# A change to a kernel

A Trainium2 kernel in Tile for eight cores. Each change is traced through the code before it is run; then its result is given, and at the end why.

## The inputs

From the reference program:

~~~python
kernel_name = 'mk_seq_preln_d1_jaxref_r4_c34ff3'
~~~

The reference program's inputs, by name, type and shape, before any split over the cores:

~~~text
L0_attn_x: bfloat16 [16, 512, 256]
L0_attn_Wq: bfloat16 [1024, 256]
L0_attn_Wk: bfloat16 [1024, 256]
L0_attn_Wv: bfloat16 [1024, 256]
L0_attn_wq_conv: bfloat16 [1024, 1, 4]
L0_attn_wk_conv: bfloat16 [1024, 1, 4]
L0_attn_wv_conv: bfloat16 [1024, 1, 4]
L0_attn_Wfa: bfloat16 [128, 256]
L0_attn_Wfb: bfloat16 [1024, 128]
L0_attn_Wb: bfloat16 [8, 256]
L0_attn_Wga: bfloat16 [128, 256]
L0_attn_Wgb: bfloat16 [1024, 128]
L0_attn_A_log: bfloat16 [8]
L0_attn_dt_bias: bfloat16 [8, 128]
L0_attn_o_norm_w: bfloat16 [128]
L0_attn_Wo: bfloat16 [256, 1024]
L0_ffn_gate_w: bfloat16 [8, 256]
L0_ffn_wg: bfloat16 [8, 128, 256]
L0_ffn_wu: bfloat16 [8, 128, 256]
L0_ffn_wd: bfloat16 [8, 256, 128]
L0_ffn_sg: bfloat16 [128, 256]
L0_ffn_su: bfloat16 [128, 256]
L0_ffn_sd: bfloat16 [256, 128]
~~~

## The kernel

This version passes the check below.

~~~python
import ml_dtypes
import numpy as np
import concourse.bass as bass
from concourse import mybir
BF = mybir.dt.bfloat16
F32 = mybir.dt.float32
AF = mybir.ActivationFunctionType
ALU = mybir.AluOpType
NLEV = 5
LEVS = (1, 2, 4, 8, 16)
C = 32
def input_shard_spec():
    return {"L0_attn_x": (("core_a", "core_b", "hbm"), None, None)}
def _maps():
    m = np.zeros((128, 7, 128), np.float32)
    for i in range(128):
        c, li = divmod(i, C)
        for l, s in enumerate(LEVS):
            mid = li // (2 * s) * (2 * s) + s
            ts = range(mid, li + 1) if li >= mid else range(li + 1, mid)
            for t in ts:
                m[c * C + t, l, i] = 1
        for t in range(li + 1, C):
            m[c * C + t, 5, i] = 1
        for t in range(0, li + 1):
            m[c * C + t, 6, i] = 1
    return m.reshape(128, 896)
def _mask():
    m = np.zeros((128, 192), np.float32)
    for p in range(128):
        j = p % C
        for l, s in enumerate(LEVS):
            for n in range(16):
                if j // (2 * s) == n // s and j % (2 * s) < s:
                    m[p, l * 32 + n] = 1
                    m[p, l * 32 + 16 + n] = 1
        m[p, 160 + j] = 1
    return m
def kernel(tc, ins, outs):
    nc = tc.nc
    I = {k[3:]: v for k, v in ins.items()}
    out = outs[0]
    PE, ACT, DVE, POOL, SP = nc.tensor, nc.scalar, nc.vector, nc.gpsimd, nc.sync
    def const(name, arr, dt=ml_dtypes.bfloat16):
        return nc.inline_tensor(np.ascontiguousarray(arr.astype(dt)), name=name)
    sel = np.zeros((128, 8, 128), np.float32)
    for e in range(8):
        sel[e, e, :] = 1
    cM = const("c_maps", _maps())
    cMask = const("c_mask", _mask())
    cI = const("c_ident", np.eye(128))
    cIf = const("c_identf", np.eye(128), np.float32)
    tin = np.zeros((2, 64, 16, 32), np.float32)
    for par in range(2):
        for mu in range(16):
            tin[par, :, mu, 2 * mu + par] = 1
    cT = const("c_tinit", tin.reshape(128, 16, 32), np.float32)
    cSel = const("c_sel", sel.reshape(128, 1024))
    from contextlib import ExitStack
    with ExitStack() as es:
        pool = lambda name, bufs=1, **k: es.enter_context(tc.sbuf_pool(name=name, bufs=bufs, **k))
        P = pool("persist")
        pmm = es.enter_context(tc.psum_pool(name="pmm", bufs=2))
        pab = es.enter_context(tc.psum_pool(name="pab", bufs=2))
        prec = es.enter_context(tc.psum_pool(name="prec", bufs=2))
        pst = es.enter_context(tc.psum_pool(name="pst", bufs=2))
        dram = es.enter_context(tc.tile_pool(name="dr", bufs=1, space=bass.MemoryType.DRAM))
        small = pool("small", 4)
        pkq = pool("kq", 3)
        praw = pool("raw", 3)
        pg = pool("g", 4)
        pE = pool("E", 2)
        phat = pool("hat", 2)
        ppc = pool("pieces", 1)
        pkqe = pool("kqe", 8)
        pvT = pool("vT", 8)
        pkT = pool("kT", 1)
        pLB = pool("LB", 1)
        pds = pool("ds", 1)
        pgrp = pool("grp", 2)
        pT = pool("T", 1)
        pS = pool("S", 2)
        prw = pool("rw", 3)
        po = pool("o", 1)
        pog = pool("og", 1)
        ident = P.tile([128, 128], BF, name="ident")
        SP.dma_start(out=ident[:], in_=cI[:, :])
        ones = P.tile([128, 1], BF, name="ones")
        DVE.memset(ones[:], 1.0)
        mhalf = P.tile([128, 32], F32, name="mhalf")
        DVE.memset(mhalf[:], -0.5)
        xnT = P.tile([128, 2, 2, 515], BF, name="xnT")
        DVE.memset(xnT[:, :, :, 0:3], 0.0)
        WT = P.tile([128, 3, 8, 2, 128], BF, name="WT")
        dg = P.tile([128, 3, 8, 4, 128], BF, name="dg")
        wc = P.tile([128, 3, 8, 4], BF, name="wc")
        maps = P.tile([128, 896], BF, name="maps")
        mask = P.tile([128, 192], BF, name="mask")
        identf = P.tile([128, 128], F32, name="identf")
        selt = P.tile([128, 8, 128], BF, name="selt")
        WgbT = P.tile([128, 8, 128], BF, name="WgbT")
        alog = P.tile([128, 8], F32, name="alog")
        alb = P.tile([128, 8], BF, name="alb")
        negA = P.tile([128, 8], F32, name="negA")
        gT = P.tile([128, 1024], BF, name="gT")
        kblk = P.tile([128, 16, 4, 128], BF, name="kblk")
        Tblk = P.tile([128, 16, 128], BF, name="Tblk")
        Bblk = P.tile([128, 16, 128], BF, name="Bblk")
        for t in (Tblk, Bblk, kblk):
            POOL.memset(t[:], 0.0)
        WoT = P.tile([128, 8, 256], BF, name="WoT")
        wguT = P.tile([128, 9, 2, 2, 128], BF, name="wguT")
        wdT = P.tile([128, 9, 256], BF, name="wdT")
        gwT = P.tile([128, 2, 8], BF, name="gwT")
        cwpad = P.tile([128, 2, 128], BF, name="cwpad")
        DVE.memset(cwpad[:], 0.0)
        onw = P.tile([128, 1], BF, name="onw")
        onh = P.tile([128, 1], F32, name="onh")
        early = ExitStack()
        epool = lambda name, bufs=1: early.enter_context(tc.sbuf_pool(name=name, bufs=bufs))
        xnp = epool("xn", 4)
        pea = epool("ea", 1)
        dtb = pea.tile([128, 512], BF, name="dtb")
        WfaT = pea.tile([128, 2, 128], BF, name="WfaT")
        WgaT = pea.tile([128, 2, 128], BF, name="WgaT")
        WbT = pea.tile([128, 2, 8], BF, name="WbT")
        WfbT = pea.tile([128, 8, 128], BF, name="WfbT")
        aT = pea.tile([128, 1024], BF, name="aT")
        pxs = epool("xs", 1)
        psp = epool("sp", 1)
        xs = pxs.tile([128, 8, 256], BF, name="xs")
        xv = I["attn_x"][:, :, :].rearrange("b (q t) d -> t b q d", t=128)
        for b in range(2):
            SP.dma_start(out=xs[:, b * 4:b * 4 + 4], in_=xv[:, b])
        stg = epool("stg", 2)
        wnat = []
        for i, (n, cn) in enumerate((("Wk", "wk_conv"), ("Wq", "wq_conv"), ("Wv", "wv_conv"))):
            SP.dma_start(out=wc[:, i], in_=I["attn_" + cn][:, :, :].rearrange("(h c) o k -> c h (o k)", c=128))
        def load_w(i):
            n = ("Wk", "Wq", "Wv")[i]
            t = phat.tile([128, 8, 256], BF, name="hat")
            SP.dma_start(out=t[:], in_=I["attn_" + n][:, :].rearrange("(h c) d -> c h d", c=128))
            wnat.append(t)
        load_w(0)
        load_w(1)
        def rsq(o, i, n):
            POOL.tensor_tensor(out=o, in0=i, in1=mhalf[:, 0:n], op=ALU.pow)
        def layernorm(src, dst, n):
            st = small.tile([128, 2, 6], F32, name="bnst")
            mv = small.tile([128, 2, 2], F32, name="bnmv")
            rs = small.tile([128, 2], F32, name="bnrs")
            for i in range(n):
                DVE.bn_stats(out=st[:, i], in_=src[i])
                DVE.bn_aggr(out=mv[:, i], in_=st[:, i])
            DVE.tensor_scalar_add(out=rs[:, 0:n], in0=mv[:, 0:n, 1], scalar1=1e-5)
            rr = small.tile([128, 2], F32, name="bnrr")
            rsq(rr[:, 0:n], rs[:, 0:n], n)
            for i in range(n):
                DVE.tensor_scalar(out=dst[i], in0=src[i], scalar1=mv[:, i, 0:1], scalar2=rr[:, i:i + 1],
                                  op0=ALU.subtract, op1=ALU.mult)
        for q in range(4):
            xn = [xnp.tile([128, 256], BF, name="xn") for _ in range(2)]
            layernorm([xs[:, b * 4 + q, :] for b in range(2)], [t[:] for t in xn], 2)
            ps = pmm.tile([128, 2, 2, 128], BF, name="mm")
            for b in range(2):
                for hf in range(2):
                    PE.transpose(ps[:, hf, b], xn[b][:, hf * 128:(hf + 1) * 128], ident[:])
            ACT.copy(out=xnT[:, :, :, 3 + q * 128:131 + q * 128], in_=ps[:])
        def wprep(i, g):
            ps = pmm.tile([128, 4, 2, 128], BF, name="mm")
            for h in range(4):
                for hf in range(2):
                    PE.transpose(ps[:, h, hf], wnat[i][:, g * 4 + h, hf * 128:(hf + 1) * 128], ident[:])
            ACT.copy(out=WT[:, i, g * 4:g * 4 + 4], in_=ps[:])
            for h in range(g * 4, g * 4 + 4):
                for k in range(4):
                    DVE.tensor_scalar(out=dg[:, i, h, k], in0=ident[:], scalar1=wc[:, i, h, k:k + 1], scalar2=0.5,
                                      op0=ALU.mult, op1=ALU.mult)
        def load_T(dst, src_ap, rows, cols, p=None):
            t = (p or stg).tile([128, 256], BF, name="stg")
            SP.dma_start(out=t[0:rows, 0:cols], in_=src_ap)
            nb = cols // 128
            ps = pmm.tile([128, 2, 128], BF, name="mm")
            for j in range(nb):
                PE.transpose(ps[:, j, 0:rows], t[0:rows, j * 128:(j + 1) * 128], ident[0:rows, 0:rows])
            ACT.copy(out=dst, in_=ps[:, 0:nb, 0:rows])
        bD = dram.tile([4, 16, 4, 32], F32, name="bD")
        def lowrank():
            load_T(WfaT[:], I["attn_Wfa"][:, :], 128, 256)
            load_T(WgaT[:], I["attn_Wga"][:, :], 128, 256)
            load_T(WbT[:], I["attn_Wb"][:, :], 8, 256)
            for n, dst in (("Wfb", WfbT), ("Wgb", WgbT)):
                t = pkqe.tile([128, 8, 128], BF, name="kqe")
                SP.dma_start(out=t[:], in_=I["attn_" + n][:, :].rearrange("(h c) r -> c h r", c=128))
                ps = pmm.tile([128, 8, 128], BF, name="mm")
                for h in range(8):
                    PE.transpose(ps[:, h], t[:, h], ident[:])
                ACT.copy(out=dst[:], in_=ps[:])
            DVE.memset(dtb[:], 0.0)
            SP.dma_start(out=dtb[0:2, :], in_=I["attn_dt_bias"][:, :].rearrange("(o h) d -> o (h d)", o=2))
            SP.dma_start(out=alb[:], in_=I["attn_A_log"][:].rearrange("(o h) -> o h", o=1).to_broadcast([128, 8]))
            SP.dma_start(out=selt[:], in_=cSel[:, :].rearrange("p (e m) -> p e m", e=8))
            SP.dma_start(out=maps[:], in_=cM[:, :])
            SP.dma_start(out=mask[:], in_=cMask[:, :])
            SP.dma_start(out=identf[:], in_=cIf[:, :])
            ACT.activation(out=alog[:], in_=alb[:], func=AF.Exp)
            DVE.tensor_scalar(out=negA[:], in0=alog[:], scalar1=1e30, scalar2=-1.0, op0=ALU.min, op1=ALU.mult)
            for dst, w in ((aT, WfaT), (gT, WgaT)):
                for b in range(2):
                    ps = pmm.tile([128, 512], F32, name="mm")
                    for hf in range(2):
                        PE.matmul(ps[:], w[:, hf], xnT[:, hf, b, 3:515], start=hf == 0, stop=hf == 1)
                    ACT.copy(out=dst[:, b * 512:(b + 1) * 512], in_=ps[:])
            for b in range(2):
                brow = pT.tile([8, 512], F32, name="T")
                ps = pmm.tile([128, 512], F32, name="mm")
                for hf in range(2):
                    PE.matmul(ps[0:8], WbT[:, hf], xnT[:, hf, b, 3:515], start=hf == 0, stop=hf == 1)
                ACT.activation(out=brow[:], in_=ps[0:8], func=AF.Tanh, scale=0.5)
                DVE.tensor_scalar(out=brow[:], in0=brow[:], scalar1=0.5, scalar2=0.5, op0=ALU.mult, op1=ALU.add)
                for g in range(2):
                    SP.dma_start(out=bD[b * 2 + g].rearrange("x h t -> h x t"),
                                 in_=brow[g * 4:(g + 1) * 4].rearrange("h (x t) -> h x t", t=32))
        kqs = {}
        LAST = [None]
        def conv(q, i, h, dst):
            ps = pmm.tile([128, 2, 131], F32, name="mm")
            for hf in range(2):
                PE.matmul(ps[:], WT[:, i, h, hf], xnT[:, hf, :, q * 128:q * 128 + 131], start=hf == 0, stop=hf == 1)
            raw = praw.tile([128, 2, 131], BF, name="raw")
            ACT.copy(out=raw[:], in_=ps[:])
            ps = pmm.tile([128, 2, 128], F32, name="mm")
            for k in range(4):
                LAST[0] = PE.matmul(ps[:], dg[:, i, h, k], raw[:, :, k:k + 128], start=k == 0, stop=k == 3)
            th = praw.tile([128, 256], F32, name="th", bufs=2)
            ACT.activation(out=th[:], in_=ps[:].rearrange("p b t -> p (b t)"), func=AF.Tanh)
            DVE.scalar_tensor_tensor(out=dst.rearrange("p (x h t) -> p x h t", h=4, t=32)[:, :, h % 4],
                                     in0=th[:].rearrange("p (x t) -> p x t", t=32), scalar=1.0,
                                     in1=ps[:].rearrange("p b (c t) -> p (b c) t", t=32), op0=ALU.add, op1=ALU.mult)
        def proj(q):
            for g in range(2):
                kq = pkq.tile([128, 2, 2, 512], BF, name="kq")
                kqs[q, g] = kq
                for i in range(2):
                    if q == 0 and g == 0:
                        wprep(i, 0)
                        wprep(i, 1)
                        if i == 0:
                            load_w(2)
                    for h in range(g * 4, g * 4 + 4):
                        conv(q, i, h, kq[:, i].rearrange("p b x -> p (b x)"))
        def projv(q):
            vT = [None] * 4
            for g in range(2):
                v = pkq.tile([128, 2, 512], BF, name="v", bufs=1)
                if q == 0 and g == 0:
                    wprep(2, 0)
                    wprep(2, 1)
                for h in range(g * 4, g * 4 + 4):
                    conv(q, 2, h, v[:].rearrange("p b x -> p (b x)"))
                for b in range(2):
                    ps = pmm.tile([128, 4, 128], F32, name="mm")
                    for c in range(4):
                        PE.matmul(ps[:, c], v[:, b, c * 128:(c + 1) * 128], ident[:], start=True, stop=True)
                    t = pvT.tile([128, 4, 128], BF, name="vT")
                    ACT.copy(out=t[:], in_=ps[:])
                    vT[b * 2 + g] = t
            return vT
        gD = dram.tile([4, 4, 128, 512], BF, name="gD")
        def decay(q):
            for u in range(4):
                b, g = divmod(u, 2)
                ps = pab.tile([128, 512], F32, name="ab")
                PE.matmul(ps[:], aT[:, b * 512 + q * 128:b * 512 + (q + 1) * 128],
                          WfbT[:, g * 4:(g + 1) * 4].rearrange("p h c -> p (h c)"), start=True, stop=False)
                PE.matmul(ps[:], selt[:, g], dtb[:], start=False, stop=True)
                gt = pg.tile([128, 4, 128], BF, name="g")
                sp = psp.tile([128, 4, 128], F32, name="sp")
                ACT.activation(out=sp[:].rearrange("p h c -> p (h c)"), in_=ps[:], func=AF.Softplus)
                POOL.tensor_tensor(out=gt[:], in0=sp[:], in1=negA[:, g * 4:g * 4 + 4].unsqueeze(2).to_broadcast([128, 4, 128]),
                                   op=ALU.mult)
                SP.dma_start(out=gD[q, u], in_=gt[:].rearrange("p h c -> p (h c)"))
        def front(q):
            G = {}
            gs = [None] * 4
            for u in (0, 2, 1, 3):
                gs[u] = pg.tile([128, 4, 128], BF, name="g")
                SP.dma_start(out=gs[u][:].rearrange("p h c -> p (h c)"), in_=gD[q, u])
            decs = pgrp.tile([128, 16, 4], F32, name="decs")
            Lc = pLB.tile([128, 16, 32], BF, name="Lc")
            Bc = pLB.tile([128, 16, 32], BF, name="Bc")
            POOL.memset(Lc[:], 0.0)
            nneg = pgrp.tile([128, 16], F32, name="nneg")
            npos = pgrp.tile([128, 16], F32, name="npos")
            qterm = pgrp.tile([128, 16], F32, name="qterm")
            G.update(decs=decs, nneg=nneg, qterm=qterm)
            nps = pab.tile([128, 2, 4, 4], F32, name="ab")
            for g in range(2):
                sq = phat.tile([128, 2, 8, 128], BF, name="hat")
                f = kqs[q, g][:].rearrange("p i b x -> p (i b x)")
                POOL.tensor_tensor(out=sq[:].rearrange("p i c x -> p (i c x)"), in0=f, in1=f, op=ALU.mult)
                for i in range(2):
                    for b in range(2):
                        for c in range(4):
                            PE.matmul(nps[:, i, b * 2 + g, c:c + 1], sq[:, i, b * 4 + c], ones[:], start=True, stop=True)
            nps = nps[:].rearrange("p i u c -> p (i u c)")
            kin = small.tile([128, 16], F32, name="kin")
            DVE.tensor_scalar(out=kin[:], in0=nps[:, 0:16], scalar1=1 / 128, scalar2=1e-6, op0=ALU.mult, op1=ALU.add)
            DVE.tensor_scalar(out=qterm[:], in0=nps[:, 16:32], scalar1=0.16384 / 128, scalar2=1.6384e-7, op0=ALU.mult, op1=ALU.add)
            kinv = small.tile([128, 16], F32, name="kinv")
            rsq(kinv[:], kin[:], 16)
            DVE.tensor_scalar_mul(out=nneg[:], in0=kinv[:], scalar1=-(128.0 ** -0.5))
            DVE.tensor_scalar_mul(out=npos[:], in0=kinv[:], scalar1=128.0 ** -0.5)
            ps = pab.tile([16, 128], F32, name="ab")
            PE.transpose(ps[:], npos[:], identf[:])
            nT = pds.tile([16, 128], F32, name="nT")
            DVE.tensor_copy(out=nT[:], in_=ps[:])
            nD = dram.tile([16, 4, 32], F32, name=f"nD{q}")
            SP.dma_start(out=nD[:].rearrange("c h t -> c (h t)"), in_=nT[:])
            nP = pds.tile([128, 32], F32, name="nP")
            bP = pds.tile([128, 32], F32, name="bP")
            for par in range(2):
                SP.dma_start(out=nP[par * 64:par * 64 + 64], in_=nD[:].rearrange("c h t -> (c h) t"))
                for u in range(4):
                    SP.dma_start(out=bP[par * 64 + u * 16:par * 64 + u * 16 + 16], in_=bD[u, q * 4:q * 4 + 4].rearrange("c h t -> (c h) t"))
            dl = pds.tile([128, 32], F32, name="dl")
            gm = pds.tile([128, 32], F32, name="gm")
            DVE.tensor_tensor(out=dl[:], in0=nP[:], in1=bP[:], op=ALU.mult)
            DVE.tensor_tensor(out=gm[:], in0=nP[:], in1=dl[:], op=ALU.mult)
            T = pT.tile([128, 16, 32], F32, name="T")
            SP.dma_start(out=T[:], in_=cT[:, :, :])
            kT = pkT.tile([128, 16, 128], BF, name="kT")
            G["kqe"] = [None] * 4
            for u in (0, 2, 1, 3):
                b, g = divmod(u, 2)
                cs = slice(u * 4, u * 4 + 4)
                kqe = pkqe.tile([128, 2, 4, 4, 32], BF, name="kqe")
                G["kqe"][u] = kqe
                kqef = kqe[:].rearrange("p k c h t -> p k (c h t)")
                ke = praw.tile([128, 512], BF, name="ke", bufs=1)
                pieces = ppc.tile([128, 4, 192], BF, name="pieces")
                for c2 in range(2):
                    xs2 = slice(c2 * 256, c2 * 256 + 256)
                    E = pE.tile([128, 7, 2, 4, 32], BF, name="E")
                    for h in range(4):
                        ps = pab.tile([128, 7, 64], F32, name="ab")
                        PE.matmul(ps[:], gs[u][:, h], maps[:].rearrange("p (m i) -> p m i", i=128)[:, :, c2 * 64:c2 * 64 + 64], start=True, stop=True)
                        ACT.activation(out=E[:, :, :, h], in_=ps[:].rearrange("p m (c t) -> p m c t", t=32), func=AF.Exp)
                    hat = phat.tile([128, 2, 5, 256], BF, name="hat")
                    src = kqs[q, g][:, :, b, xs2]
                    Ef = E[:].rearrange("p m c h t -> p m (c h t)")
                    for k in range(2):
                        DVE.tensor_tensor(out=hat[:, k], in0=Ef[:, 0:5], in1=src[:, k:k + 1].to_broadcast([128, 5, 256]), op=ALU.mult)
                    POOL.tensor_tensor(out=ke[:, xs2], in0=Ef[:, 5], in1=src[:, 0], op=ALU.mult)
                    POOL.tensor_tensor(out=kqef[:, :, xs2], in0=Ef[:, 6:7].to_broadcast([128, 2, 256]), in1=src, op=ALU.mult)
                    POOL.tensor_copy(out=decs[:, u * 4 + c2 * 2:u * 4 + c2 * 2 + 2], in_=E[:, 6, :, :, 31])
                    ab = pab.tile([128, 2, 192], F32, name="ab")
                    for cc in range(2):
                        for h in range(4):
                            o = ab[32 * h:32 * h + 32, cc]
                            x0 = cc * 128 + h * 32
                            for l, s in enumerate(LEVS):
                                rhs = hat[:, :, l, x0:x0 + 32].rearrange("p k (n two s) -> p k n two s", two=2, s=s)[:, :, :, 1, :]
                                PE.matmul(o[:, l * 32:l * 32 + 32], hat[:, 0, l, x0:x0 + 32], rhs, start=True, stop=True)
                            PE.matmul(o[:, 160:192], src[:, 0, x0:x0 + 32], src[:, 1, x0:x0 + 32], start=True, stop=True)
                    DVE.tensor_tensor(out=pieces[:, c2 * 2:c2 * 2 + 2], in0=ab[:],
                                      in1=mask[:].unsqueeze(1).to_broadcast([128, 2, 192]), op=ALU.mult)
                Lb, Bb = Lc[:, cs], Bc[:, cs]
                POOL.tensor_copy(out=Bb, in_=pieces[:, :, 160:192])
                for l, s in enumerate(LEVS):
                    for k, (eng, t) in enumerate(((DVE, Lb), (POOL, Bb))):
                        o = t.rearrange("p c (n two s) -> p c n two s", two=2, s=s)[:, :, :, 1, :]
                        i = pieces[:, :, l * 32 + k * 16:l * 32 + k * 16 + 16].rearrange("p c (n s) -> p c n s", s=s)
                        eng.tensor_tensor(out=o, in0=o, in1=i, op=ALU.add)
                ps = pab.tile([128, 4, 128], F32, name="ab")
                for c in range(4):
                    PE.matmul(ps[:, c], ke[:, c * 128:(c + 1) * 128], ident[:], start=True, stop=True)
                ACT.copy(out=kT[:, cs], in_=ps[:])
            aD = dram.tile([16, 128, 32], BF, name=f"aD{q}")
            SP.dma_start(out=aD[:].rearrange("c p i -> p c i"), in_=Lc[:])
            Bk = Bblk
            for h in range(4):
                hs = slice(32 * h, 32 * h + 32)
                ACT.dma_start(out=kblk[hs, :, h], in_=kT[hs])
                POOL.dma_start(out=Bk[hs, :, hs], in_=Bc[hs])
            G.update(gm=gm, dl=dl, T=T, aD=aD)
            return G
        def subst(q, G):
            gm, dl, T, aD = G["gm"], G["dl"], G["T"], G["aD"]
            Lp = pds.tile([128, 32, 32], BF, name="Lp")
            for par in range(2):
                SP.dma_start(out=Lp[par * 64:par * 64 + 64], in_=aD[:].rearrange("c (h j) i -> (c h) j i", h=4))
            POOL.tensor_tensor(out=Lp[:], in0=Lp[:], in1=gm[:].unsqueeze(1).to_broadcast([128, 32, 32]), op=ALU.mult)
            for j in range(31):
                n = 31 - j
                a = j // 2 + 1
                tmp = pds.tile([128, 160], F32, name="tmp")
                tv = tmp[:, 0:a * n].rearrange("p (m i) -> p m i", i=n)
                POOL.tensor_tensor(out=tv, in0=Lp[:, j:j + 1, j + 1:].to_broadcast([128, a, n]),
                                  in1=T[:, 0:a, j:j + 1].to_broadcast([128, a, n]), op=ALU.mult)
                POOL.tensor_tensor(out=T[:, 0:a, j + 1:], in0=T[:, 0:a, j + 1:], in1=tv, op=ALU.subtract)
            T2 = pds.tile([128, 16, 32], BF, name="T2")
            tD = dram.tile([16, 4, 32, 32], BF, name=f"tD{q}")
            for par in range(2):
                ph = slice(par * 64, par * 64 + 64)
                d = dl[ph].rearrange("p (m two) -> p two m", two=2)[:, par]
                POOL.tensor_tensor(out=T2[ph], in0=T[ph], in1=d.unsqueeze(2).to_broadcast([64, 16, 32]), op=ALU.mult)
                SP.dma_start(out=tD[:].rearrange("c h (m two) i -> two (c h) m i", two=2)[par], in_=T2[ph])
            for h in range(4):
                hs = slice(32 * h, 32 * h + 32)
                SP.dma_start(out=Tblk[hs, :, hs], in_=tD[:, h].rearrange("c m i -> m c i"))
        OG = {}
        S = [None] * 4
        def chain(q, G):
            oS = [po.tile([128, 4, 128], BF, name=f"oS{u}") for u in range(4)]
            ss = [po.tile([128, 4], F32, name=f"ss{u}") for u in range(4)]
            Bk = Bblk
            for c in range(4):
                for u in range(4):
                    b, g = divmod(u, 2)
                    cc = u * 4 + c
                    kqe = G["kqe"][u]
                    first = q == 0 and c == 0
                    last = q == 3 and c == 3
                    R = G["vT"][u][:, c]
                    pwo = prec.tile([128, 3, 128], F32, name="rec")
                    if not first:
                        for h in range(4):
                            PE.matmul(pwo[32 * h:32 * h + 32, 0], kqe[:, 0, c, h], S[u][:, h], start=True, stop=True)
                        Rt = prw.tile([128, 128], BF, name="R")
                        DVE.scalar_tensor_tensor(out=Rt[:], in0=pwo[:, 0], scalar=G["nneg"][:, cc:cc + 1], in1=R, op0=ALU.mult, op1=ALU.add)
                        R = Rt[:]
                    PE.matmul(pwo[:, 1], Tblk[:, cc], R, start=True, stop=True)
                    W = prw.tile([128, 128], BF, name="W")
                    ACT.copy(out=W[:], in_=pwo[:, 1])
                    o = pwo[:, 2]
                    if not first:
                        for h in range(4):
                            PE.matmul(pwo[32 * h:32 * h + 32, 2], kqe[:, 1, c, h], S[u][:, h], start=True, stop=False, skip_group_check=True)
                    PE.matmul(o, Bk[:, cc], W[:], start=first, stop=True, skip_group_check=True)
                    if not last:
                        st = pst.tile([128, 4, 128], F32, name="st")
                        for h in range(4):
                            PE.matmul(st[:, h], kblk[:, cc, h], W[:], start=True, stop=True)
                        Sn = pS.tile([128, 4, 128], BF, name=f"S{u}")
                        if not first:
                            for h in range(4):
                                DVE.scalar_tensor_tensor(out=Sn[:, h], in0=S[u][:, h], scalar=G["decs"][:, cc, h:h + 1], in1=st[:, h],
                                                         op0=ALU.mult, op1=ALU.add)
                        else:
                            DVE.tensor_copy(out=Sn[:], in_=st[:])
                        S[u] = Sn
                    ACT.copy(out=oS[u][:, c], in_=o)
                    sqd = prw.tile([128, 128], BF, name="sqd")
                    ACT.activation(out=sqd[:], in_=o, func=AF.Square, accum_out=ss[u][:, c:c + 1])
            for u in range(4):
                b, g = divmod(u, 2)
                r0 = small.tile([128, 4], F32, name="r0")
                DVE.scalar_tensor_tensor(out=r0[:], in0=ss[u][:], scalar=1 / 128, in1=G["qterm"][:, u * 4:u * 4 + 4], op0=ALU.mult, op1=ALU.add)
                r = small.tile([128, 4], F32, name="r1")
                rsq(r[:], r0[:], 4)
                on = po.tile([128, 4, 128], BF, name="on")
                for k in range(4):
                    ACT.activation(out=on[:, k], in_=oS[u][:, k], func=AF.Copy, scale=r[:, k:k + 1])
                gp = prec.tile([128, 4, 128], F32, name="rec")
                tok = slice(b * 512 + q * 128, b * 512 + (q + 1) * 128)
                for h in range(4):
                    PE.matmul(gp[:, h], WgbT[:, g * 4 + h], gT[:, tok], start=True, stop=True)
                gt = po.tile([128, 512], BF, name="gt")
                ACT.activation(out=gt[:], in_=gp[:].rearrange("p h t -> p (h t)"), func=AF.Tanh, scale=0.5)
                oT = prec.tile([128, 4, 4, 32], F32, name="rec")
                for k in range(4):
                    PE.matmul(oT[:, :, k], on[:, k], ident[:], start=True, stop=True)
                og = pog.tile([128, 4, 128], BF, name=f"og{u}")
                DVE.scalar_tensor_tensor(out=og[:].rearrange("p h t -> p (h t)"), in0=gt[:], scalar=1.0,
                                         in1=oT[:].rearrange("p h c t -> p (h c t)"), op0=ALU.add, op1=ALU.mult)
                OG[q, u] = og
        def prep_ffn():
            SP.dma_start(out=onw[:], in_=I["attn_o_norm_w"][:].rearrange("(v o) -> v o", o=1))
            DVE.tensor_scalar_mul(out=onh[:], in0=onw[:], scalar1=0.5)
            wo = pkT.tile([128, 2, 1024], BF, name="kT")
            SP.dma_start(out=wo[:], in_=I["attn_Wo"][:, :].rearrange("(m o) c -> o m c", o=128))
            for h4 in range(2):
                ps = pmm.tile([128, 4, 256], BF, name="mm")
                for h in range(4):
                    for m in range(2):
                        PE.transpose(ps[:, h, m * 128:(m + 1) * 128], wo[:, m, (h4 * 4 + h) * 128:(h4 * 4 + h + 1) * 128], ident[:])
                ACT.activation(out=WoT[:, h4 * 4:h4 * 4 + 4], in_=ps[:], func=AF.Copy, scale=onh[:])
            load_T(gwT[:], I["ffn_gate_w"][:, :], 8, 256)
            wgu, wd = {}, {}
            for e0, e1 in ((0, 5), (5, 9)):
                t = phat.tile([128, e1 - e0, 2, 256], BF, name="hat")
                for z, (n, sn) in enumerate((("wg", "sg"), ("wu", "su"))):
                    n8 = min(e1, 8) - e0
                    SP.dma_start(out=t[:, 0:n8, z], in_=I["ffn_" + n][e0:e0 + n8].rearrange("e f d -> f e d"))
                    if e1 == 9:
                        SP.dma_start(out=t[:, n8, z], in_=I["ffn_" + sn][:, :])
                for e in range(e0, e1):
                    wgu[e] = t[:, e - e0]
            for e0, e1 in ((0, 6), (6, 9)):
                t = pE.tile([128, e1 - e0, 2, 128], BF, name="E")
                for e in range(e0, e1):
                    SP.dma_start(out=t[:, e - e0], in_=(I["ffn_wd"][e] if e < 8 else I["ffn_sd"][:, :]).rearrange("(m p) f -> p m f", p=128))
                    wd[e] = t[:, e - e0]
            for e in range(9):
                ps = pmm.tile([128, 6, 128], BF, name="mm")
                for z in range(2):
                    for hf in range(2):
                        PE.transpose(ps[:, z * 2 + hf], wgu[e][:, z, hf * 128:(hf + 1) * 128], ident[:])
                for m in range(2):
                    PE.transpose(ps[:, 4 + m], wd[e][:, m], ident[:])
                ACT.copy(out=wguT[:, e].rearrange("p z f c -> p (z f c)"), in_=ps[:, 0:4].rearrange("p a c -> p (a c)"))
                ACT.activation(out=wdT[:, e], in_=ps[:, 4:6].rearrange("p a c -> p (a c)"), func=AF.Copy, scale=0.5)
        def final(q):
            x1 = pf.tile([128, 2, 256], F32, name="x1")
            xr = pf.tile([128, 2, 256], BF, name="xr")
            SP.dma_start(out=xr[:], in_=I["attn_x"][:, q * 128:(q + 1) * 128, :].rearrange("b t d -> t b d"))
            for b in range(2):
                tt = b * 4 + q
                ps = pmm.tile([128, 256], F32, name="mm")
                for hh in range(8):
                    PE.matmul(ps[:], OG[q, b * 2 + hh // 4][:, hh % 4], WoT[:, hh], start=hh == 0, stop=hh == 7)
                DVE.tensor_tensor(out=x1[:, b], in0=ps[:], in1=xr[:, b], op=ALU.add)
            xn = pf.tile([128, 2, 256], BF, name="xn2")
            layernorm([x1[:, b] for b in range(2)], [xn[:, b] for b in range(2)], 2)
            ps = pmm.tile([128, 2, 2, 128], BF, name="mm")
            for b in range(2):
                for hf in range(2):
                    PE.transpose(ps[:, hf, b], xn[:, b, hf * 128:(hf + 1) * 128], ident[:])
            xT = pf.tile([128, 2, 256], BF, name="xT")
            ACT.copy(out=xT[:], in_=ps[:].rearrange("p f b t -> p f (b t)"))
            cwT = pf.tile([128, 256], BF, name="cwT")
            pc = pmm.tile([128, 256], BF, name="mm")
            for b in range(2):
                lg = pmm.tile([128, 8], F32, name="mm")
                for hf in range(2):
                    PE.matmul(lg[:], xT[:, hf, b * 128:(b + 1) * 128], gwT[:, hf], start=hf == 0, stop=hf == 1)
                m8 = small.tile([128, 8], F32, name="m8")
                DVE.max(out=m8[:], in_=lg[:])
                nm = small.tile([128, 1], F32, name="nm")
                DVE.tensor_scalar_mul(out=nm[:], in0=m8[:, 0:1], scalar1=-1.0)
                ex = small.tile([128, 8], F32, name="ex")
                sm = small.tile([128, 1], F32, name="sm")
                ACT.activation(out=ex[:], in_=lg[:], func=AF.Exp, bias=nm[:], accum_out=sm[:])
                rs = small.tile([128, 1], F32, name="rs")
                DVE.reciprocal(out=rs[:], in_=sm[:])
                DVE.scalar_tensor_tensor(out=ex[:], in0=lg[:], scalar=m8[:, 1:2], in1=ex[:], op0=ALU.is_ge, op1=ALU.mult)
                DVE.tensor_scalar_mul(out=cwpad[:, b, 0:8], in0=ex[:], scalar1=rs[:])
                PE.transpose(pc[:, b * 128:(b + 1) * 128], cwpad[:, b], ident[:])
            DVE.tensor_copy(out=cwT[:], in_=pc[:])
            hh = pf.tile([128, 9, 256], BF, name="hh", bufs=1)
            for e in range(9):
                ps = pmm.tile([128, 2, 256], F32, name="mm")
                for z in range(2):
                    for hf in range(2):
                        PE.matmul(ps[:, z], wguT[:, e, z, hf], xT[:, hf], start=hf == 0, stop=hf == 1)
                th = pf.tile([128, 256], F32, name="th2")
                ACT.activation(out=th[:], in_=ps[:, 0], func=AF.Tanh, scale=0.5)
                s = pf.tile([128, 256], F32, name="s", bufs=1)
                DVE.scalar_tensor_tensor(out=s[:], in0=th[:], scalar=1.0, in1=ps[:, 0], op0=ALU.add, op1=ALU.mult)
                if e < 8:
                    s2 = pf.tile([128, 256], BF, name="s2")
                    cw = pmm.tile([128, 256], F32, name="mm")
                    PE.matmul(cw[:], selt[:, e], cwT[:], start=True, stop=True)
                    DVE.tensor_tensor(out=s2[:], in0=cw[:], in1=s[:], op=ALU.mult)
                    s = s2
                DVE.tensor_tensor(out=hh[:, e], in0=ps[:, 1], in1=s[:], op=ALU.mult)
            fin = pf.tile([128, 2, 256], BF, name="fin")
            for b in range(2):
                y = pmm.tile([128, 256], F32, name="mm")
                for e in range(9):
                    LAST[0] = PE.matmul(y[:], hh[:, e, b * 128:(b + 1) * 128], wdT[:, e], start=e == 0, stop=e == 8)
                DVE.tensor_tensor(out=fin[:, b], in0=y[:], in1=x1[:, b], op=ALU.add)
            every = dram.tile([128, 8, 512], BF, name=f"every{q}")
            mine = dram.tile([128, 512], BF, name=f"mine{q}")
            SP.dma_start(out=mine[:], in_=fin[:].rearrange("p b d -> p (b d)"))
            with tc.collective(replica_groups=[list(range(8))], shared_outs=[every[:]], sems=1) as cc:
                (recv,) = cc.sems
                inc = cc.remote_dma_broadcast_einops(every[:], mine[:], remote_sem=recv, repeat="R p f -> S p R f")
                cc.wait_inc(recv, inc, acquire=[every[:]])
            ov = out[:, q * 128:(q + 1) * 128, :].rearrange("(r b) t d -> b t r d", b=2)
            for b in range(2):
                SP.dma_start(out=ov[b], in_=every[:, :, b * 256:(b + 1) * 256])
        lowrank()
        for q in range(4):
            decay(q)
        proj(0)
        prep_ffn()
        G = front(0)
        G["vT"] = projv(0)
        early.close()
        pf = pool("ffn", 1, reuse_waits="tile")
        subst(0, G)
        proj(1)
        for q in range(4):
            if q:
                subst(q, G)
                if q < 3:
                    proj(q + 1)
                final(q - 1)
            with tc.issue_after(LAST[0].ins):
                chain(q, G)
            if q < 3:
                G = front(q + 1)
                G["vT"] = projv(q + 1)
        final(3)
~~~

## The check

Each version is built for the chip and then run in the instruction-level simulator with its race detector on. The run must end, and the outputs must be finite and agree with the reference within bounds. A version can fail by a data race, a semaphore race, a deadlock, NaN or inf, wrong values, a read of memory that it has not written, or a refusal by the build. The simulator fills memory that was never written with NaN and refuses most reads of bytes that still belong to an earlier tile. Tile gives a tile its slot at its first write; tiles of one tag take their slots in the order in which the code first writes them, while other ready work may be reordered; a deadlock over slots is found when the kernel is built. The race detector takes semaphore waits and drains, with what follows from them, as order. Queue order serves between TensorE's matmuls and transposes, except in the row-tile case below; on another engine it does not order a compute instruction's write after an earlier compute instruction's read, whatever the distance. It also counts as data races, when nothing orders them, two engines on one PSUM bank and 32-partition quadrant, reads included; two matmuls from different row tiles of one tiling mode into one bank and quadrant; and two Pool instructions in which different Q7 cores both read or both write the same 16 partitions, the cores being counted from each operand's start partition. A wait on an engine's compute instruction covers its earlier compute instructions. Most reads of SBUF or PSUM bytes last written under another tensor's name are refused, padding included.

## Change 1, to the kernel above

~~~diff
--- before.py
+++ after.py
@@ -71,7 +71,7 @@
         pg = pool("g", 4)
         pE = pool("E", 2)
         phat = pool("hat", 2)
-        ppc = pool("pieces", 1)
+        ppc = pool("pieces", 2)
         pkqe = pool("kqe", 8)
         pvT = pool("vT", 8)
         pkT = pool("kT", 1)
@@ -127,12 +127,10 @@
         WfbT = pea.tile([128, 8, 128], BF, name="WfbT")
         aT = pea.tile([128, 1024], BF, name="aT")
         pxs = epool("xs", 1)
-        psp = epool("sp", 1)
         xs = pxs.tile([128, 8, 256], BF, name="xs")
         xv = I["attn_x"][:, :, :].rearrange("b (q t) d -> t b q d", t=128)
         for b in range(2):
             SP.dma_start(out=xs[:, b * 4:b * 4 + 4], in_=xv[:, b])
-        stg = epool("stg", 2)
         wnat = []
         for i, (n, cn) in enumerate((("Wk", "wk_conv"), ("Wq", "wq_conv"), ("Wv", "wv_conv"))):
             SP.dma_start(out=wc[:, i], in_=I["attn_" + cn][:, :, :].rearrange("(h c) o k -> c h (o k)", c=128))
@@ -176,8 +174,8 @@
                 for k in range(4):
                     DVE.tensor_scalar(out=dg[:, i, h, k], in0=ident[:], scalar1=wc[:, i, h, k:k + 1], scalar2=0.5,
                                       op0=ALU.mult, op1=ALU.mult)
-        def load_T(dst, src_ap, rows, cols, p=None):
-            t = (p or stg).tile([128, 256], BF, name="stg")
+        def load_T(dst, src_ap, rows, cols):
+            t = pkqe.tile([128, 256], BF, name="kqe")
             SP.dma_start(out=t[0:rows, 0:cols], in_=src_ap)
             nb = cols // 128
             ps = pmm.tile([128, 2, 128], BF, name="mm")
@@ -229,7 +227,7 @@
                 PE.matmul(ps[:], WT[:, i, h, hf], xnT[:, hf, :, q * 128:q * 128 + 131], start=hf == 0, stop=hf == 1)
             raw = praw.tile([128, 2, 131], BF, name="raw")
             ACT.copy(out=raw[:], in_=ps[:])
-            ps = pmm.tile([128, 2, 128], F32, name="mm")
+            ps = pst.tile([128, 2, 128], F32, name="st")
             for k in range(4):
                 LAST[0] = PE.matmul(ps[:], dg[:, i, h, k], raw[:, :, k:k + 128], start=k == 0, stop=k == 3)
             th = praw.tile([128, 256], F32, name="th", bufs=2)
@@ -238,26 +236,20 @@
                                      in0=th[:].rearrange("p (x t) -> p x t", t=32), scalar=1.0,
                                      in1=ps[:].rearrange("p b (c t) -> p (b c) t", t=32), op0=ALU.add, op1=ALU.mult)
         def proj(q):
+            vT = [None] * 4
             for g in range(2):
                 kq = pkq.tile([128, 2, 2, 512], BF, name="kq")
                 kqs[q, g] = kq
-                for i in range(2):
+                v = pkq.tile([128, 2, 512], BF, name="v", bufs=1)
+                for i in range(3):
                     if q == 0 and g == 0:
                         wprep(i, 0)
                         wprep(i, 1)
                         if i == 0:
                             load_w(2)
+                    d = kq[:, i] if i < 2 else v[:]
                     for h in range(g * 4, g * 4 + 4):
-                        conv(q, i, h, kq[:, i].rearrange("p b x -> p (b x)"))
-        def projv(q):
-            vT = [None] * 4
-            for g in range(2):
-                v = pkq.tile([128, 2, 512], BF, name="v", bufs=1)
-                if q == 0 and g == 0:
-                    wprep(2, 0)
-                    wprep(2, 1)
-                for h in range(g * 4, g * 4 + 4):
-                    conv(q, 2, h, v[:].rearrange("p b x -> p (b x)"))
+                        conv(q, i, h, d.rearrange("p b x -> p (b x)"))
                 for b in range(2):
                     ps = pmm.tile([128, 4, 128], F32, name="mm")
                     for c in range(4):
@@ -275,7 +267,7 @@
                           WfbT[:, g * 4:(g + 1) * 4].rearrange("p h c -> p (h c)"), start=True, stop=False)
                 PE.matmul(ps[:], selt[:, g], dtb[:], start=False, stop=True)
                 gt = pg.tile([128, 4, 128], BF, name="g")
-                sp = psp.tile([128, 4, 128], F32, name="sp")
+                sp = pE.tile([128, 4, 128], F32, name="E")
                 ACT.activation(out=sp[:].rearrange("p h c -> p (h c)"), in_=ps[:], func=AF.Softplus)
                 POOL.tensor_tensor(out=gt[:], in0=sp[:], in1=negA[:, g * 4:g * 4 + 4].unsqueeze(2).to_broadcast([128, 4, 128]),
                                    op=ALU.mult)
@@ -331,40 +323,46 @@
             SP.dma_start(out=T[:], in_=cT[:, :, :])
             kT = pkT.tile([128, 16, 128], BF, name="kT")
             G["kqe"] = [None] * 4
-            for u in (0, 2, 1, 3):
+            kes, pcs, hats = {}, {}, {}
+            def first(u, c2):
                 b, g = divmod(u, 2)
+                if c2 == 0:
+                    G["kqe"][u] = pkqe.tile([128, 2, 4, 4, 32], BF, name="kqe")
+                    kes[u] = praw.tile([128, 512], BF, name="ke", bufs=2)
+                    pcs[u] = ppc.tile([128, 4, 192], BF, name="pieces")
+                kqef = G["kqe"][u][:].rearrange("p k c h t -> p k (c h t)")
+                xs2 = slice(c2 * 256, c2 * 256 + 256)
+                E = pE.tile([128, 7, 2, 4, 32], BF, name="E")
+                for h in range(4):
+                    ps = pab.tile([128, 7, 64], F32, name="ab")
+                    PE.matmul(ps[:], gs[u][:, h], maps[:].rearrange("p (m i) -> p m i", i=128)[:, :, c2 * 64:c2 * 64 + 64], start=True, stop=True)
+                    ACT.activation(out=E[:, :, :, h], in_=ps[:].rearrange("p m (c t) -> p m c t", t=32), func=AF.Exp)
+                hat = phat.tile([128, 2, 5, 256], BF, name="hat")
+                src = kqs[q, g][:, :, b, xs2]
+                Ef = E[:].rearrange("p m c h t -> p m (c h t)")
+                for k in range(2):
+                    DVE.tensor_tensor(out=hat[:, k], in0=Ef[:, 0:5], in1=src[:, k:k + 1].to_broadcast([128, 5, 256]), op=ALU.mult)
+                POOL.tensor_tensor(out=kes[u][:, xs2], in0=Ef[:, 5], in1=src[:, 0], op=ALU.mult)
+                POOL.tensor_tensor(out=kqef[:, :, xs2], in0=Ef[:, 6:7].to_broadcast([128, 2, 256]), in1=src, op=ALU.mult)
+                POOL.tensor_copy(out=decs[:, u * 4 + c2 * 2:u * 4 + c2 * 2 + 2], in_=E[:, 6, :, :, 31])
+                hats[u, c2] = hat, src
+            def second(u, c2):
+                hat, src = hats[u, c2]
+                pieces = pcs[u]
+                ab = pab.tile([128, 2, 192], F32, name="ab")
+                for cc in range(2):
+                    for h in range(4):
+                        o = ab[32 * h:32 * h + 32, cc]
+                        x0 = cc * 128 + h * 32
+                        for l, s in enumerate(LEVS):
+                            rhs = hat[:, :, l, x0:x0 + 32].rearrange("p k (n two s) -> p k n two s", two=2, s=s)[:, :, :, 1, :]
+                            PE.matmul(o[:, l * 32:l * 32 + 32], hat[:, 0, l, x0:x0 + 32], rhs, start=True, stop=True)
+                        PE.matmul(o[:, 160:192], src[:, 0, x0:x0 + 32], src[:, 1, x0:x0 + 32], start=True, stop=True)
+                DVE.tensor_tensor(out=pieces[:, c2 * 2:c2 * 2 + 2], in0=ab[:],
+                                  in1=mask[:].unsqueeze(1).to_broadcast([128, 2, 192]), op=ALU.mult)
+                if c2 == 0:
+                    return
                 cs = slice(u * 4, u * 4 + 4)
-                kqe = pkqe.tile([128, 2, 4, 4, 32], BF, name="kqe")
-                G["kqe"][u] = kqe
-                kqef = kqe[:].rearrange("p k c h t -> p k (c h t)")
-                ke = praw.tile([128, 512], BF, name="ke", bufs=1)
-                pieces = ppc.tile([128, 4, 192], BF, name="pieces")
-                for c2 in range(2):
-                    xs2 = slice(c2 * 256, c2 * 256 + 256)
-                    E = pE.tile([128, 7, 2, 4, 32], BF, name="E")
-                    for h in range(4):
-                        ps = pab.tile([128, 7, 64], F32, name="ab")
-                        PE.matmul(ps[:], gs[u][:, h], maps[:].rearrange("p (m i) -> p m i", i=128)[:, :, c2 * 64:c2 * 64 + 64], start=True, stop=True)
-                        ACT.activation(out=E[:, :, :, h], in_=ps[:].rearrange("p m (c t) -> p m c t", t=32), func=AF.Exp)
-                    hat = phat.tile([128, 2, 5, 256], BF, name="hat")
-                    src = kqs[q, g][:, :, b, xs2]
-                    Ef = E[:].rearrange("p m c h t -> p m (c h t)")
-                    for k in range(2):
-                        DVE.tensor_tensor(out=hat[:, k], in0=Ef[:, 0:5], in1=src[:, k:k + 1].to_broadcast([128, 5, 256]), op=ALU.mult)
-                    POOL.tensor_tensor(out=ke[:, xs2], in0=Ef[:, 5], in1=src[:, 0], op=ALU.mult)
-                    POOL.tensor_tensor(out=kqef[:, :, xs2], in0=Ef[:, 6:7].to_broadcast([128, 2, 256]), in1=src, op=ALU.mult)
-                    POOL.tensor_copy(out=decs[:, u * 4 + c2 * 2:u * 4 + c2 * 2 + 2], in_=E[:, 6, :, :, 31])
-                    ab = pab.tile([128, 2, 192], F32, name="ab")
-                    for cc in range(2):
-                        for h in range(4):
-                            o = ab[32 * h:32 * h + 32, cc]
-                            x0 = cc * 128 + h * 32
-                            for l, s in enumerate(LEVS):
-                                rhs = hat[:, :, l, x0:x0 + 32].rearrange("p k (n two s) -> p k n two s", two=2, s=s)[:, :, :, 1, :]
-                                PE.matmul(o[:, l * 32:l * 32 + 32], hat[:, 0, l, x0:x0 + 32], rhs, start=True, stop=True)
-                            PE.matmul(o[:, 160:192], src[:, 0, x0:x0 + 32], src[:, 1, x0:x0 + 32], start=True, stop=True)
-                    DVE.tensor_tensor(out=pieces[:, c2 * 2:c2 * 2 + 2], in0=ab[:],
-                                      in1=mask[:].unsqueeze(1).to_broadcast([128, 2, 192]), op=ALU.mult)
                 Lb, Bb = Lc[:, cs], Bc[:, cs]
                 POOL.tensor_copy(out=Bb, in_=pieces[:, :, 160:192])
                 for l, s in enumerate(LEVS):
@@ -374,8 +372,14 @@
                         eng.tensor_tensor(out=o, in0=o, in1=i, op=ALU.add)
                 ps = pab.tile([128, 4, 128], F32, name="ab")
                 for c in range(4):
-                    PE.matmul(ps[:, c], ke[:, c * 128:(c + 1) * 128], ident[:], start=True, stop=True)
+                    PE.matmul(ps[:, c], kes[u][:, c * 128:(c + 1) * 128], ident[:], start=True, stop=True)
                 ACT.copy(out=kT[:, cs], in_=ps[:])
+            halves = [(u, c2) for u in (0, 2, 1, 3) for c2 in range(2)]
+            for i, uc in enumerate(halves):
+                first(*uc)
+                if i:
+                    second(*halves[i - 1])
+            second(*halves[-1])
             aD = dram.tile([16, 128, 32], BF, name=f"aD{q}")
             SP.dma_start(out=aD[:].rearrange("c p i -> p c i"), in_=Lc[:])
             Bk = Bblk
@@ -511,6 +515,7 @@
                     PE.transpose(ps[:, 4 + m], wd[e][:, m], ident[:])
                 ACT.copy(out=wguT[:, e].rearrange("p z f c -> p (z f c)"), in_=ps[:, 0:4].rearrange("p a c -> p (a c)"))
                 ACT.activation(out=wdT[:, e], in_=ps[:, 4:6].rearrange("p a c -> p (a c)"), func=AF.Copy, scale=0.5)
+        FF, cwTs, mines = {}, {}, {}
         def final(q):
             x1 = pf.tile([128, 2, 256], F32, name="x1")
             xr = pf.tile([128, 2, 256], BF, name="xr")
@@ -529,7 +534,9 @@
                     PE.transpose(ps[:, hf, b], xn[:, b, hf * 128:(hf + 1) * 128], ident[:])
             xT = pf.tile([128, 2, 256], BF, name="xT")
             ACT.copy(out=xT[:], in_=ps[:].rearrange("p f b t -> p f (b t)"))
+            FF[q] = x1, xT
             cwT = pf.tile([128, 256], BF, name="cwT")
+            cwTs[q] = cwT
             pc = pmm.tile([128, 256], BF, name="mm")
             for b in range(2):
                 lg = pmm.tile([128, 8], F32, name="mm")
@@ -548,6 +555,9 @@
                 DVE.tensor_scalar_mul(out=cwpad[:, b, 0:8], in0=ex[:], scalar1=rs[:])
                 PE.transpose(pc[:, b * 128:(b + 1) * 128], cwpad[:, b], ident[:])
             DVE.tensor_copy(out=cwT[:], in_=pc[:])
+        def final_b(q):
+            x1, xT = FF[q]
+            cwT = cwTs[q]
             hh = pf.tile([128, 9, 256], BF, name="hh", bufs=1)
             for e in range(9):
                 ps = pmm.tile([128, 2, 256], F32, name="mm")
@@ -560,7 +570,7 @@
                 DVE.scalar_tensor_tensor(out=s[:], in0=th[:], scalar=1.0, in1=ps[:, 0], op0=ALU.add, op1=ALU.mult)
                 if e < 8:
                     s2 = pf.tile([128, 256], BF, name="s2")
-                    cw = pmm.tile([128, 256], F32, name="mm")
+                    cw = prec.tile([128, 256], F32, name="rec")
                     PE.matmul(cw[:], selt[:, e], cwT[:], start=True, stop=True)
                     DVE.tensor_tensor(out=s2[:], in0=cw[:], in1=s[:], op=ALU.mult)
                     s = s2
@@ -571,12 +581,13 @@
                 for e in range(9):
                     LAST[0] = PE.matmul(y[:], hh[:, e, b * 128:(b + 1) * 128], wdT[:, e], start=e == 0, stop=e == 8)
                 DVE.tensor_tensor(out=fin[:, b], in0=y[:], in1=x1[:, b], op=ALU.add)
+            mines[q] = dram.tile([128, 512], BF, name=f"mine{q}")
+            SP.dma_start(out=mines[q][:], in_=fin[:].rearrange("p b d -> p (b d)"))
+        def gather(q):
             every = dram.tile([128, 8, 512], BF, name=f"every{q}")
-            mine = dram.tile([128, 512], BF, name=f"mine{q}")
-            SP.dma_start(out=mine[:], in_=fin[:].rearrange("p b d -> p (b d)"))
             with tc.collective(replica_groups=[list(range(8))], shared_outs=[every[:]], sems=1) as cc:
                 (recv,) = cc.sems
-                inc = cc.remote_dma_broadcast_einops(every[:], mine[:], remote_sem=recv, repeat="R p f -> S p R f")
+                inc = cc.remote_dma_broadcast_einops(every[:], mines[q][:], remote_sem=recv, repeat="R p f -> S p R f")
                 cc.wait_inc(recv, inc, acquire=[every[:]])
             ov = out[:, q * 128:(q + 1) * 128, :].rearrange("(r b) t d -> b t r d", b=2)
             for b in range(2):
@@ -584,23 +595,26 @@
         lowrank()
         for q in range(4):
             decay(q)
-        proj(0)
+        vT = proj(0)
         prep_ffn()
         G = front(0)
-        G["vT"] = projv(0)
+        G["vT"] = vT
         early.close()
         pf = pool("ffn", 1, reuse_waits="tile")
-        subst(0, G)
-        proj(1)
         for q in range(4):
+            subst(q, G)
             if q:
-                subst(q, G)
-                if q < 3:
-                    proj(q + 1)
-                final(q - 1)
+                final_b(q - 1)
+            if q < 3:
+                vT = proj(q + 1)
             with tc.issue_after(LAST[0].ins):
                 chain(q, G)
+            if q == 3:
+                for z in range(3):
+                    gather(z)
+            final(q)
             if q < 3:
                 G = front(q + 1)
-                G["vT"] = projv(q + 1)
-        final(3)
+                G["vT"] = vT
+        final_b(3)
+        gather(3)
~~~

### Trace

1. The diff, hunk by hunk.
 - `ppc` goes from 1 to 2 buffers. Pools `sp` and `stg` go.
 - `load_T` stages in tag `kqe`.
 - `conv`'s second PSUM tile moves from `mm` to `pst` tag `st`.
 - `proj` absorbs `projv` and returns `vT`.
 - `decay`'s `sp` tile moves to `pE` tag `E`.
 - `front`'s body is split into `first` and `second`, skewed by one half, and `ke` goes to 2 buffers.
 - `final` is split into `final`, `final_b` and `gather`. `cw` moves to `prec` tag `rec`.
 - The main loop is reordered.

2. Staging in `kqe`: is the slot big enough, and are only written bytes read? A slot holds 2*4*4*32*2 = 2048 B and the stage needs 512. With `rows=8` the DMA writes `t[0:rows, 0:cols]` and the transpose reads `t[0:rows, ...]`. Six early uses (three `load_T`, `Wfb`, `Wgb`, `gwT`) rotate through eight slots, each finished by its transposes. This closes.

3. `sp` in `E`: 512 fp32 = 2048 B against 3584 B. The Softplus writes all of it, then Pool reads it. Pool touches SBUF only, so the operand is legal.

4. PSUM: `st` at [128,2,128] fp32 is 1 KiB of a 2 KiB slot. `cw` at [128,256] fp32 in `rec` is 1 KiB, and `rec` already holds 2 KiB tiles. No new pool exists, so the eight banks (four pools, two each) are unchanged. Two live tiles never share a bank, so no collision arises between live tiles.

5. Weights in `hat` (2 slots): `load_w(0)` and `load_w(1)` fill both. `load_w(2)` comes after `wprep(0,0)` and `wprep(0,1)`, which read `wnat[0]`. `wprep(2,*)` now runs inside `proj(0)`, before `prep_ffn` takes `hat`. `wnat[2]` is present when i == 2. No cycle.

6. Does the skew in `front` deadlock on slots?
 - First trips: `first(0,0)` takes hat slot 0. `first(0,1)` takes slot 1. `second(0,0)` frees slot 0. `first(2,0)` takes slot 0. `second(0,1)` frees slot 1.
 - A hat is thus needed only after the second that reads the one two halves back.
 - `ke` for u=2 is written before `second(0,1)` reads `ke` for u=0: two buffers suffice. u=1 arrives after `second(0,1)`.
 - `pieces` behaves the same way. Tag `ab` tiles are each evacuated by ACT or DVE before a later one needs the slot.
 - The last half is emptied by `second(*halves[-1])`, so every column of `kT`, `Lc` and `Bc` is written before the DMAs.

7. `vT`: `proj(1)` runs before `chain(0)`, so eight tiles of tag `vT` are live and there are eight slots. `proj(2)` needs the four that `chain(0)` read, and `chain(0)` precedes it. `kq` has three slots. `front(q)` has read both of its tiles before `proj(q+1)`. The single `v` is read by its identity matmuls before g=1 rewrites it.

8. Can `issue_after(LAST[0].ins)` close a cycle? For q = 0 to 2 `LAST` is the last conv matmul of `proj(q+1)`, whose inputs are `xnT`, weights and `raw`, none of them from `chain(q)`. For q = 3 it is `final_b(2)`'s last `y` matmul, fed by `final(2)`. No edge returns from the chain.

9. `final(q)` writes `x1`, `xT` and `cwT`, and `final_b(q)` reads them before `final(q+1)` rewrites the single buffers. `OG[q,u]` is read by `final(q)` before `chain(q+1)`. `mines[q]` is stored before `gather(q)` broadcasts it, under its own name per q. Each gather has its own semaphore and `every{q}` tile. These close.

10. Space: permanent pools grow by 1536 (`pieces`) + 1024 (`ke`) = 2560 B, while the removed pools belonged to `early`. Is the later peak, with `ffn` open, still inside the limit? The total is close and needs bytes per partition, with each tile rounded to 32 B.
 - `persist`: the three large ones, `dg` 24576, `kblk` 16384 and `WT` 12288, make 53248. `wguT` 9216, `wdT` 4608, `xnT` 4128, and `Tblk`, `Bblk`, `WoT` at 4096 each add 30240. `selt`, `WgbT`, `gT` add 6144, `maps` 1792, `mask` 384, `identf` and `cwpad` 1024, `ident` 256, `wc` 192, `mhalf` 128. The seven tiny tiles (`ones`, `alog`, `alb`, `negA`, `gwT`, `onw`, `onh`) add 224. Sum 93632.
 - `small`: 13 tags round to 512, times 4 = 2048.
 - `kq` 3*4096 + 2048 = 14336. `raw` 3*544 + 2*1024 + 2*1024 = 5728. `g` 4096. `E` 7168. `hat` 10240. `pieces` 3072. `kqe` 16384. `vT` 8192. `kT` 4096. `LB` 2048.
 - `ds` 512+512+2048+640+1024 = 4736. `grp` 896. `T` 2048. `S` 8192. `rw` 2304. `o` 4096+128+1024+1024 = 6272. `og` 4096.
 - These sum to 199584.

11. The two peaks on that base.
 - `early` now: `xn` 2048, `ea` 6176, `xs` 4096 = 12320, giving 211904.
 - `ffn`: `x1` 2048, `xr`, `xn2`, `xT` 3072, `cwT` 512, `hh` 4608, `th2` 1024, `s` 1024, `s2` 512, `fin` 1024 = 13824, giving 213408.
 - The Trainium skill's SBUF page gives 224 KiB active less 16 KiB of descriptor scratch, about 208 KiB, or 212992 B. The second peak exceeds that by 416 B.
 - Check against the passing kernel: its base is 197024. With `early` at 15392 the total is 212416, and with `ffn` it is 210848. Both are below 212992, consistent with its passing by 576 B. Removing `sp` and `stg` lowers only the early peak; the late one rises by the full 2560.

12. How firm is this? Without the 32-byte rounding the late peak would be about 212388 and would fit, so the verdict leans on the padding and on the page's approximate limit. `reuse_waits="tile"` only concerns reuse of the bytes that `early` frees; it makes no space, since every other pool stays open in `es`.

13. Weighing: dataflow, slot order, banks and the collective all close. The one open place is the allocation of `ffn`, met during the build on every schedule. The forecast is a refusal for lack of SBUF space, with a real remainder for a pass if the rounding or limit is slightly kinder.

Verdict before the run: the build refuses it (chance of passing: 36 in 100).

### Result

The version was refused by the build.

~~~text
ValueError: Not enough space for pool "ffn" with 13.5 kb per partition, max_allocated=0 in MemoryType.SB. There was 12.9375 kb per partition left
Pool allocated at kernel.py:61
~~~

## Trying a fix

Steps 10 and 11 found the late overflow; by the build's message the extra `pieces` and `ke` buffers leave 12.9375 KiB for `ffn`, which asks 13.5, so 576 B are missing. The short-lived `th2` can share the identically shaped `th` slots of `raw`, returning 1024 B while both new buffers stay.

~~~diff
--- before.py
+++ after.py
@@ -565,5 +565,5 @@
                     for hf in range(2):
                         PE.matmul(ps[:, z], wguT[:, e, z, hf], xT[:, hf], start=hf == 0, stop=hf == 1)
-                th = pf.tile([128, 256], F32, name="th2")
+                th = praw.tile([128, 256], F32, name="th", bufs=2)
                 ACT.activation(out=th[:], in_=ps[:, 0], func=AF.Tanh, scale=0.5)
                 s = pf.tile([128, 256], F32, name="s", bufs=1)
~~~

`ffn` falls from 13824 B to 12800 B against 13248 B left, a margin of 448 B, and `raw` does not grow. Each `th` is written whole by ACT and last read by the next DVE instruction, before any later `th`, so the shared rotation adds no wait on later code. The remaining risk is a second fault in the reordered loop or the skewed `front`, where the trace and a recheck of slots found none. Chance of passing: 83 in 100.

The patched version passed the check.

The run confirms that the change builds and passes with the late peak lowered by 1024 B; the patched version was not run on a chip. The patch cures the fault and keeps both added buffers. It gives up separate slots: the tanh tiles of `conv` and `final_b` now rotate through the same two. Another place to mend is `ppc`: one buffer there would return 1536 B, though no run tested that.

## Why change 1 failed

SBUF must hold every pool open at the same moment, so each peak has to fit by itself. The removed `psp` and `stg` gave back 3072 B, but only inside `early`, which `early.close()` frees before the late pool is placed, so they do nothing there. In the passing kernel that pool had 15808 B for its 13824, since the 2560 B of added buffers were not in `es`.

On a chip. The build refuses this version, so no program exists and nothing reaches a chip.

The trace in hindsight. Steps 10 and 11 decided it: the late peak, not the early one, overflows, and their itemised sum for that pool is exact.

Step 11's "exceeds that by 416 B" holds only against the assumed 212992 B; the 12.9375 KiB left, and so the 576 B missing, come from the build's message and not from steps 10 and 11. The itemised base of 199584 B recounts correctly, so room for pools ended at 212832 B, 160 B under the assumed limit. The message does not say where those 160 B go.

By the same limit "passing by 576 B" becomes 416 B, if the 160 B also apply there.

The doubt of step 12 about rounding and the limit is settled for the refusal.

Step 6 is false in "`pieces` behaves the same way". A `pieces` tile is first written in `second`, not in `first`, so the tile for u=2 takes its slot in `second(2,0)`, after `second(0,1)` has read the one for u=0. By slot order one buffer would still have served.

To carry over. When a change adds buffers to long-lived pools and pays for them from a pool closed earlier, add up each peak separately in padded bytes, and treat the SBUF page's "about 208 KiB" as approximate when the margin is a few hundred bytes.
